# A change to a kernel

A Trainium2 kernel in raw Bass. Each change is traced through the code before it is run; then its result is given, and at the end why.

## The inputs

From the reference program:

~~~python
kernel_name = 'mk_gnn_ffn_d2_gnn_r8_d0b781'
~~~

The reference program's inputs, by name, type and shape:

~~~text
x: float32 [2500, 256]
src: int32 [80000]
dst: int32 [80000]
edge_type_8: int32 [80000]
L0_gnn_basis: float32 [4, 256, 256]
L0_gnn_comp: float32 [8, 4]
L0_gnn_loop_weight: float32 [256, 256]
L0_gnn_bias_param: float32 [256]
L0_ffn_attention_mask: float32 [8, 1, 1, 512]
L0_ffn_wr: float32 [256, 1]
L0_ffn_br: float32 [1]
L0_ffn_w1: float32 [256, 1024]
L0_ffn_b1: float32 [1024]
L0_ffn_w2: float32 [1024, 256]
L0_ffn_b2: float32 [256]
L1_gnn_g0: float32 [256]
L1_gnn_b0: float32 [256]
L1_gnn_W1a: float32 [256, 256]
L1_gnn_b1a: float32 [256]
L1_gnn_g1: float32 [256]
L1_gnn_bt1: float32 [256]
L1_gnn_W1b: float32 [256, 256]
L1_gnn_b1b: float32 [256]
L1_gnn_W2a: float32 [256, 256]
L1_gnn_b2a: float32 [256]
L1_gnn_g2: float32 [256]
L1_gnn_bt2: float32 [256]
L1_gnn_W2b: float32 [256, 256]
L1_gnn_b2b: float32 [256]
L1_ffn_sW1: float32 [256, 256]
L1_ffn_sb1: float32 [256]
L1_ffn_sW2: float32 [256, 128]
L1_ffn_sb2: float32 [128]
L1_ffn_sW3: float32 [128, 256]
L1_ffn_sb3: float32 [256]
L1_ffn_eW1: float32 [4, 256, 128]
L1_ffn_eb1: float32 [4, 128]
L1_ffn_eW2: float32 [4, 128, 64]
L1_ffn_eb2: float32 [4, 64]
L1_ffn_eW3: float32 [4, 64, 256]
L1_ffn_eb3: float32 [4, 256]
L1_ffn_gW: float32 [256, 4]
L1_ffn_gb: float32 [4]
~~~

## The kernel

This version passes the check below. Parts that the changes do not touch are left out, as marked.

~~~python
from contextlib import ExitStack
import concourse.bass as bass
from concourse import mybir
F32 = mybir.dt.float32
BF16 = mybir.dt.bfloat16
I32 = mybir.dt.int32
U16 = mybir.dt.uint16
ALU = mybir.AluOpType
ACT = mybir.ActivationFunctionType
AX = mybir.AxisListType.X
P = 128
N = 2500
D = 256
KD = D // P
E = 80000
TP = 125
NT = N // TP
TG = 4
G = NT // TG
GN = TP * TG
CH = E // P
CJ = CH // TP
U = 4
PRE = U
PAD = PRE + CH + 3 * U
R = 8
NB = 4
H = 1024
HM = H // P
KEEP = 1249
EPS = 1e-5
NE = 4
EH1, EH2 = 128, 64
FAR = 4096.0
EDGE_BANKS = (7, 0, 7)
SPREAD_BANKS = (((7, 0), (0, 0)), ((1, 0), (0, P)))
PARTS = 3
EXACT = 254.0
AB_ACT, AB_DVE = (0, 2, 4), (1, 3)
AB = 5
TB = 8
M3 = ((7, 5, 6), (2, 3, 4))
BLOCKS = [(0, 8), (8, 16), (16, 20)]
class Count:
    def __init__(self, sem):
        self.sem, self.base, self.k, self.reg, self.per = sem, 0, 0, None, 0
    def step(self, ins):
        ins.then_inc(self.sem, 1)
        self.k += 1
        return self.at(self.k)
    def at(self, k):
        return self.base + k if self.reg is None else self.reg * self.per + (self.base + k)
    def enter(self, reg, per):
        self.base, self.k, self.reg, self.per = self.base + self.k, 0, reg, per
    def leave(self, trips):
        assert self.k == self.per, (self.k, self.per)
        self.base, self.k, self.reg = self.base + trips * self.per, 0, None
def gnn_ffn_kernel(nc, a, out, h_table, x_table):
    with ExitStack() as ctx:
        def sb(name, shape, dt=F32):
            return ctx.enter_context(nc.sbuf_tensor(name, shape, dt))
        def sem(name):
            return ctx.enter_context(nc.semaphore(name))
        bank = [ctx.enter_context(nc.psum_tensor(f"bank{i}", [P, 512], F32)) for i in range(8)]
        bank16 = [b[:, :].bitcast(BF16) for b in bank]
        class Area:
            def __init__(self, name, words):
                self.t, self.words, self.n = sb(name, [P, words]), words, 0
            def take(self, words, parts=P, dt=None):
                v = self.t[0:parts, self.n:self.n + words]
                self.n += words
                assert self.n <= self.words, (self.n, self.words)
                return v if dt is None else v.bitcast(dt)
            def anew(self, at=0):
                self.n = at
                return self
        NH = N // 2
        X = sb("X", [TP, NT, D])
# ... lines 79 to 84 left out
        ones = sb("ones", [P, P])
# ... lines 86 to 92 left out
        earlier = sb("earlier", [TP, TG * NE * NE])
# ... lines 94 to 116 left out
        over = sb("over", [TP, NT])
        over_max = sb("over_max", [TP, 1])
        flag = sb("flag", [1, 1], I32)
# ... lines 120 to 145 left out
        AT = adj.anew().take(NT * NH, TP, BF16).rearrange("p (t n) -> p t n", t=NT)
        at_flat = adj.anew().take(NT * NH, TP, BF16)
        XT = rows.anew().take(KD * N).rearrange("p (k n) -> p k n", k=KD)
        mid.anew()
        WB = mid.take(N)
# ... lines 151 to 159 left out
        Y = rows.anew().take(NT * D, TP).rearrange("p (t d) -> p t d", t=NT)
        Ys = mid.anew().take(PARTS * NT * D // 2, TP, BF16).rearrange("p (t s d) -> p t s d", s=PARTS, t=NT)
        ZT = mid.anew(mid.words - KD * N).take(KD * N).rearrange("p (g k n) -> p g k n", g=G, k=KD)
# ... lines 163 to 189 left out
        pair = adj.take(2 * TG * NE * NE, TP).rearrange("p (i n) -> p i n", i=2)
        ld_edges, ld_x0, ld_x, ld_w0 = sem("ld_edges"), sem("ld_x0"), sem("ld_x"), sem("ld_w0")
        ld_small, ld_ffn, ld_gin, ld_moe = sem("ld_small"), sem("ld_ffn"), sem("ld_gin"), sem("ld_moe")
        consts = sem("consts")
        dve_order = sem("dve_order")
        dve_passed, sp_passed, pool_passed = sem("dve_passed"), sem("sp_passed"), sem("pool_passed")
        edges_f, edges_t, edges_ev = sem("edges_f"), sem("edges_t"), sem("edges_ev")
        spread_ok, spread_bc, lohi_ok, lohi_t, rng_ok = (sem(n) for n in (
            "spread_ok", "spread_bc", "lohi_ok", "lohi_t", "rng_ok"))
        ln_var, ln_rstd, ln_nrm, ln_t, ln_ev = (sem(n) for n in (
            "ln_var", "ln_rstd", "ln_nrm", "ln_t", "ln_ev"))
        early_cols = sem("early_cols")
        w0_ok, h_mm, h_act, h_dve, hst_free, h_stored, table_ok = (sem(n) for n in (
            "w0_ok", "h_mm", "h_act", "h_dve", "hst_free", "h_stored", "table_ok"))
        hst_dma = [sem(f"hst_dma{i}") for i in range(2)]
        used, hot, slot_ok = sem("used"), sem("hot"), sem("slot_ok")
        gathered = [sem(f"gathered{u}") for u in range(U)]
        tile_sum, tile_read, a_act, a_dve, over_ok, at_t, at_ev, at_ok = (sem(n) for n in (
            "tile_sum", "tile_read", "a_act", "a_dve", "over_ok", "at_t", "at_ev", "at_ok"))
        split_a, split_d, u_mm, u_act, u_dve = (sem(n) for n in ("split_a", "split_d", "u_mm", "u_act", "u_dve"))
        over_max_ok, over_mm, flag_ok = sem("over_max_ok"), sem("over_mm"), sem("flag_ok")
        few_table, few_dma, few_slot, few_used, few_made, few_sum, few_read, few_t, few_ev, few_xt = (sem(n) for n in (
            "few_table", "few_dma", "few_slot", "few_used", "few_made", "few_sum", "few_read", "few_t", "few_ev", "few_xt"))
        few_landed = [sem(f"few_landed{u}") for u in range(U)]
        wr_ok, wb_mm, wb_ok, diag_ok, x_plus = (sem(n) for n in ("wr_ok", "wb_mm", "wb_ok", "diag_ok", "x_plus"))
        f1, f1e, f2, f2e = sem("f1"), sem("f1e"), sem("f2"), sem("f2e")
        bn_ve_ok, bn_rs_ok, bn_ok, bn_mm, bn_row_ok, y_ok, x_st = (sem(n) for n in (
            "bn_ve_ok", "bn_rs_ok", "bn_ok", "bn_mm", "bn_row_ok", "y_ok", "x_st"))
        c1, c1e, c1s, zs_ok, c2, c2e = (sem(n) for n in ("c1", "c1e", "c1s", "zs_ok", "c2", "c2e"))
        m1, m1e, m2, m2e, mg, mg_ev, mexp, mc, m3, m3e, o_ok, o_st, e2_ones = (sem(n) for n in (
            "m1", "m1e", "m2", "m2e", "mg", "mg_ev", "mexp", "mc", "m3", "m3e", "o_ok", "o_st", "e2_ones"))
        ctx.enter_context(nc.allow_non_contiguous_dma(reason="bias columns and per-tile rows"))
        block = ctx.enter_context(nc.Block())
        LN = {"stage0": 0, "stage1": 1, "stage2": 2, "stage3": 3}
        @block.sync
        def _(sp):
            def node_dma(dst, src, lo, hi, s):
                sp.dma_start(dst(0, lo), src(0, lo)).then_inc(s, 16)
                sp.dma_start(dst(lo, hi), src(lo, hi)).then_inc(s, 16)
            xv = a["x"].rearrange("(t p) d -> p t d", p=TP)
            node_dma(lambda l, h: X[l:h, 0:TG, :], lambda l, h: xv[l:h, 0:TG, :], 112, TP, ld_x0)
            sp.dma_start(comp_bc[:, :], a["L0_gnn_comp"].rearrange("r b -> (r b)").partition_broadcast(P)).then_inc(ld_w0, 16)
            sp.dma_start(basis, a["L0_gnn_basis"].rearrange("b (k p) o -> p b k o", p=P)).then_inc(ld_w0, 16)
            sp.dma_start(W0[:, :, R * D:(R + 1) * D],
                         a["L0_gnn_loop_weight"].rearrange("(k p) o -> p k o", p=P)).then_inc(ld_w0, 16)
            sp.dma_start(bias_row, a["L0_gnn_bias_param"].unsqueeze(0)).then_inc(ld_w0, 16)
            node_dma(lambda l, h: X[l:h, TG:NT, :], lambda l, h: xv[l:h, TG:NT, :], 112, TP, ld_x)
            for i, name in enumerate(("src", "edge_type_8", "dst")):
                v = a[name].rearrange("(p n) -> p n", p=TP)
                node_dma(lambda l, h: edge_i[l:h, i, :], lambda l, h: v[l:h, :], 112, TP, ld_edges)
            hv = h_table.rearrange("(t p r) o -> t p (r o)", p=TP, r=R)
            with sp.Fori(0, NT // 2) as g:
                for u in range(2):
                    sp.wait_ge(h_act, g * 4 + (2 * u + 4))
                    sp.sem_inc(sp_passed, 1)
# ... lines 245 to 251 left out
            sp.sem_inc(table_ok, 1)
            sp.wait_ge(over_ok, 1 + NT)
            sp.wait_ge(at_ev, 2 + len(BLOCKS) * NT)
            sp.dma_start(w1, a["L0_ffn_w1"].rearrange("(k p) n -> p k n", p=P)).then_inc(ld_ffn, 16)
            sp.dma_start(w2, a["L0_ffn_w2"].rearrange("(k p) n -> p k n", p=P)).then_inc(ld_ffn, 16)
            sp.dma_start(b2_row, a["L0_ffn_b2"].unsqueeze(0)).then_inc(ld_ffn, 16)
            sp.wait_ge(f2e, 8 + NT)
            for i, name in enumerate(("L1_gnn_W1a", "L1_gnn_W1b", "L1_gnn_W2a", "L1_gnn_W2b")):
                sp.dma_start(gw[:, i, :, :], a[name].rearrange("(k p) n -> p k n", p=P)).then_inc(ld_gin, 16)
            for dst, name in ((b1b_row, "L1_gnn_b1b"), (b2b_row, "L1_gnn_b2b")):
                sp.dma_start(dst, a[name].unsqueeze(0)).then_inc(ld_gin, 16)
            sp.wait_ge(flag_ok, 1)
            inexact = sp.value_load(flag[0:1, 0:1], min_val=0, max_val=1)
            with sp.If(inexact > 0):
                tv = x_table.rearrange("(t p) o -> p t o", p=TP)
                for layer in range(2):
                    if layer == 0:
                        sp.wait_ge(y_ok, NT)
                    else:
                        sp.wait_ge(c2e, 4 + NT)
                    node_dma(lambda l, h: tv[l:h, :, :], lambda l, h: Y[l:h, :, :], 112, TP, few_dma)
                    sp.wait_ge(few_dma, 32 * (layer + 1))
                    sp.sem_inc(few_table, 1)
            sp.wait_ge(c2e, 4 + 2 * NT)
            moe = [(sW1, a["L1_ffn_sW1"].rearrange("(k p) n -> p k n", p=P)),
                   (sW2, a["L1_ffn_sW2"].rearrange("(k p) n -> p k n", p=P)),
                   (sW3, a["L1_ffn_sW3"]),
                   (eW1, a["L1_ffn_eW1"].rearrange("e (k p) n -> p e k n", p=P)),
                   (eW2, a["L1_ffn_eW2"].rearrange("e p n -> p e n")),
                   (eW3[0:EH2, :, :], a["L1_ffn_eW3"].rearrange("e p n -> p e n")),
                   (eW3[EH2:EH2 + 1, :, :], a["L1_ffn_eb3"].unsqueeze(0)),
                   (gW, a["L1_ffn_gW"].rearrange("(k p) n -> p k n", p=P)),
                   (sb3_row, a["L1_ffn_sb3"].unsqueeze(0)), (gb_row, a["L1_ffn_gb"].unsqueeze(0))]
            for dst, src in moe:
                sp.dma_start(dst, src).then_inc(ld_moe, 16)
            ov = out.rearrange("(t p) d -> p t d", p=TP)
            with sp.Fori(0, G) as g:
                sp.wait_ge(o_ok, g * TG + (TG + 2))
                sp.sem_inc(sp_passed, 1)
                for lo, hi in ((0, 112), (112, TP)):
                    sp.dma_start(ov[lo:hi, bass.ds(g * TG, TG), :], X[lo:hi, bass.ds(g * TG, TG), :]).then_inc(o_st, 16)
            sp.wait_ge(o_st, 32 * G)
        @block.gpsimd
        def _(pool):
            pool.memset(ident[:, :], 0.0).then_inc(consts, 1)
            pool.memset(ones[:, :], 1.0).then_inc(consts, 1)
            pool.memset(zeros[:, :], 0.0).then_inc(consts, 1)
            pool.memset(m_exact[:, :], -EXACT).then_inc(consts, 1)
# ... lines 300 to 318 left out
            pool.affine_select(out=earlier[:, :].rearrange("p (t e j) -> p t e j", t=TG, e=NE),
                               in_=earlier[:, :].rearrange("p (t e j) -> p t e j", t=TG, e=NE),
                               compare_op=ALU.is_gt, fill=0.0, base=0,
                               pattern=[[0, TG], [1, NE], [-1, NE]], channel_multiplier=0).then_inc(consts, 1)
            def ln_root(g, ln):
                pool.wait_ge(ln_var, g + (ln * G + 1))
                pool.tensor_tensor(rstd[:, bass.ds(g * TG, TG)], veps[:, :], half[0:TP, 0:TG], ALU.pow).then_inc(ln_rstd, 1)
            with pool.Fori(0, G) as g:
                ln_root(g, 0)
            def col(dst, name, **kw):
                pool.dma_start(dst, a[name].rearrange("(m p) -> p m", **kw)).then_inc(ld_small, 16)
# ... lines 330 to 354 left out
            with pool.Fori(0, G) as g:
                ln_root(g, 1)
            pool.wait_ge(at_ev, 2 + len(BLOCKS) * NT)
            step = N + TP
            own = at_flat[:, 0:(NT - 1) * step].rearrange("p (t q) -> p t q", q=step)[:, :, 0:TP]
# ... lines 360 to 362 left out
            with pool.Fori(0, G) as g:
                ln_root(g, 2)
            pool.wait_ge(flag_ok, 1)
            inexact = pool.value_load(flag[0:1, 0:1], min_val=0, max_val=1)
            pool.reg_mov(sent, 0)
            for times in range(3):
                pool.wait_ge(bn_ve_ok, 1 + times)
                pool.tensor_tensor(bn_rs[:, :], bn_ve[:, :], half[:, 0:KD], ALU.pow).then_inc(bn_rs_ok, 1)
                if times == 2:
                    break
                with pool.If(inexact > 0):
                    pool.wait_ge(few_table, 1 + times)
                    with pool.Fori(0, NT) as t:
                        first = pool.value_load(rng[0:1, bass.ds(t, 1)], min_val=1, max_val=PRE + CH - 1)
                        end = pool.value_load(rng[0:1, bass.ds(t + NT, 1)], min_val=PRE + 1, max_val=PRE + CH + 2 * U)
                        with pool.Fori(first, end, U) as c:
                            n = pool.snap(sent, min_val=0, max_val=4 * NT * PAD)
                            for u in range(U):
                                pool.wait_ge(few_slot, n + (u + 1))
                                pool.sem_inc(pool_passed, 1)
                                pool.wait_ge(few_table, 1 + times)
                                pool.indirect_dma_start(few_msg[:, u, :], None, x_table,
                                                        bass.IndirectOffsetOnAxis(slot[:, u:u + 1], 0)).then_inc(few_landed[u], 16)
                            pool.reg_add(sent, sent, U)
            pool.wait_ge(ld_moe, 16 * 10)
            pool.memset(e2[EH2:EH2 + 1, :, :], 1.0).then_inc(e2_ones, 1)
            pool.wait_ge(e2_ones, 1)
            with pool.Fori(0, G) as g:
                ln_root(g, 3)
        @block.vector
        def _(dve):
            order = Count(dve_order)
            def link(ins):
                dve.wait_ge(dve_order, order.step(ins))
            def mean_of(g, j):
                return means[:, bass.ds(g * TG + j, 1)]
            def ln_stats(g, ln):
                for j in range(TG):
                    s = order.step(nc.vector.bn_stats(stats[:, j, :], X[:, bass.ds(g * TG + j, 1), :].rearrange("p a d -> p (a d)")))
                dve.wait_ge(dve_order, s)
                dve.sem_inc(dve_passed, 1)
                for j in range(TG):
                    s = order.step(nc.vector.bn_aggr(mv[:, j, :], stats[:, j, :]))
                dve.wait_ge(dve_order, s)
                if ln == 1:
                    dve.wait_ge(ln_rstd, g + ln * G)
                nc.vector.tensor_scalar(veps[:, :], mv[:, :, 1], EPS, None, ALU.add).then_inc(ln_var, 1)
                link(nc.vector.tensor_copy(means[:, bass.ds(g * TG, TG)], mv[:, :, 0]))
            def ln_apply(g, ln):
                dve.wait_ge(ln_rstd, g + (ln * G + 1))
                dve.wait_ge(ln_t, g + (ln * G + 1))
                for j in range(TG):
                    nc.vector.tensor_scalar(nrm[:, j, :], X[:, bass.ds(g * TG + j, 1), :].rearrange("p a d -> p (a d)"),
                                            mean_of(g, j), rstd[:, bass.ds(g * TG + j, 1)], ALU.subtract, ALU.mult).then_inc(ln_nrm, 1)
            def layernorm(g, ln):
                ln_stats(g, ln)
                ln_apply(g, ln)
            LN_STEPS = 2 * TG + 1
# ... lines 421 to 453 left out
            def edge_columns(i):
                dve.wait_ge(edges_t, max(i + 1, 2))
                dst = (src_of, hrow_of, dst_of)[i]
                v = dst[:, PRE:PRE + CH].rearrange("p (q j) -> p j q", j=CJ)
                nc.vector.tensor_copy(v[:, 0:4, :], bank[EDGE_BANKS[i]][:, 0:4 * TP].rearrange("p (j q) -> p j q", j=4)).then_inc(edges_ev, 1)
                nc.vector.tensor_copy(v[:, 4, :], bank[1][:, i * TP:(i + 1) * TP]).then_inc(edges_ev, 1)
            def chunk_limits():
# ... lines 461 to 470 left out
                nc.vector.scalar_tensor_tensor(out=lohi[:, 1:2], in0=lohi[:, 0:1], scalar=float(2 * U + 1), in1=lohi[:, 1:2],
                                               op0=ALU.add, op1=ALU.max).then_inc(lohi_ok, 1)
            def ranges():
                dve.wait_ge(lohi_t, 1)
                link(nc.vector.tensor_copy(lo_row, bank[0][0:1, 0:2 * NT]))
                firsts, ends, skips = (rng[:, i * NT:(i + 1) * NT] for i in range(3))
                link(nc.vector.tensor_tensor(skips, lo_row[:, 0:NT], lo_row[:, NT:2 * NT], ALU.subtract))
                link(nc.vector.tensor_scalar(skips, skips, U - 1, None, ALU.bitwise_and))
                order.step(nc.vector.tensor_scalar(ends, lo_row[:, NT:2 * NT], float(PRE), None, ALU.add))
                link(nc.vector.tensor_scalar(firsts, lo_row[:, 0:NT], float(PRE), None, ALU.add))
                nc.vector.tensor_tensor(firsts, firsts, skips, ALU.subtract).then_inc(rng_ok, 1)
            def stage0(g, more, after=()):
                for j in range(TG):
                    dve.wait_ge(hst_free, g * TG + (j + 1))
# ... lines 485 to 519 left out
                dve.reg_add(made, made, U)
            def read_rows(t):
                dve.wait_ge(tile_sum, t + 1)
                dve.wait_ge(at_t, t * len(BLOCKS) + 1)
                dve.wait_ge(over_ok, t + 1)
                for i in AB_DVE:
                    if i == AB_DVE[1]:
                        xt = X[:, bass.ds(t, 1), :].rearrange("p a d -> p (a d)")
                        nc.vector.tensor_tensor(xt, xt, bank[0][0:TP, 0:D], ALU.add).then_inc(tile_read, 1)
                    nc.vector.tensor_copy(abf[:, i * GN:(i + 1) * GN], bank[1 + i][0:TP, 0:GN]).then_inc(a_dve, 1)
            def hot_tile(t, before):
                first = dve.value_load(rng[0:1, bass.ds(t, 1)], min_val=1, max_val=PRE + CH - 1)
                end = dve.value_load(rng[0:1, bass.ds(t + NT, 1)], min_val=PRE + 1, max_val=PRE + CH + 2 * U)
                hots(t, first, U - 1, t - 1 if before else None)
                with dve.Fori(first + U, end, U) as c:
                    hots(t, c, 0)
            hot_tile(0, False)
            with dve.Fori(1, NT) as t:
                hot_tile(t, True)
            read_rows(NT - 1)
            dve.wait_ge(tile_read, 1 + NT)
            dve.wait_ge(over_ok, 1 + NT)
            nc.vector.tensor_reduce(over_max[:, :], over[:, :], AX, ALU.max).then_inc(over_max_ok, 1)
            dve.wait_ge(ld_small, 16 * 15)
            for k in range(KD):
                nc.vector.tensor_scalar(wr_rep[:, k, :], ones[:, :], wr_col[:, k:k + 1], None, ALU.mult).then_inc(wr_ok, 1)
            def normalise_rows(g):
                ln_apply(g, 1)
                dve.wait_ge(ln_nrm, g * TG + (NT + TG))
                xg = X[:, bass.ds(g * TG, TG), :]
                return order.step(nc.vector.tensor_tensor(xg, xg, nrm, ALU.add))
            ln_stats(0, 1)
            with dve.Fori(0, G - 1) as g:
                order.enter(g, LN_STEPS + 1)
                ln_stats(g + 1, 1)
                normalise_rows(g)
            order.leave(G - 1)
            dve.wait_ge(dve_order, order.at(order.k))
            x_complete = normalise_rows(G - 1)
            dve.wait_ge(over_mm, 1)
            nc.vector.tensor_scalar(flag[:, :], bank[7][0:1, 0:1], 0.0, None, ALU.is_gt).then_inc(flag_ok, 1)
            dve.wait_ge(flag_ok, 1)
            inexact = dve.value_load(flag[0:1, 0:1], min_val=0, max_val=1)
            dve.reg_mov(made, 0)
            dve.wait_ge(wb_ok, 1 + G)
            dve.wait_ge(dve_order, x_complete)
            dve.wait_ge(ln_t, 1 + 2 * G)
            wb_t = WB[0:TP, :].rearrange("p (t q) -> p t q", t=NT)
            diag_t = diag.rearrange("p (t q) -> p t q", t=NT)
            link(nc.vector.tensor_tensor(diag_t, wb_t, ident[0:TP, 0:TP].unsqueeze(1).to_broadcast([TP, NT, TP]), ALU.mult))
            link(nc.vector.tensor_reduce(wcol[:, :], diag_t, AX, ALU.add))
            dve.sem_inc(diag_ok, 1)
            order.step(nc.vector.memset(cnt[:, 0, 0:1], 0.0))
            for t in range(NT):
                at, w = t * TP, wcol[:, t:t + 1]
                if t:
                    dve.wait_ge(dve_order, order.at(order.k - 2))
                    order.step(nc.vector.tensor_scalar(rank_tmp[0][:, 0:at], WB[0:TP, 0:at], w, None, ALU.is_ge, ALU.add,
                                                       accum_out=cnt[:, 0, t:t + 1]))
                    dve.wait_ge(dve_order, order.at(order.k - 2))
                order.step(nc.vector.tensor_scalar(rank_tmp[1][:, at:N], WB[0:TP, at:N], w, None, ALU.is_gt, ALU.add,
# ... lines 581 to 591 left out
            def first_ffn(g, odd):
                for j in range(TG):
                    dve.wait_ge(f2, g * TG + (2 * (j // 2) + 2))
                    xt = X[:, bass.ds(g * TG + j, 1), :].rearrange("p a d -> p (a d)")
                    s = order.step(nc.vector.scalar_tensor_tensor(
                        out=xt, in0=bank[4 + 2 * odd + j // 2][0:TP, j % 2 * D:(j % 2 + 1) * D],
                        scalar=gate_w[:, bass.ds(g * TG + j, 1)], in1=xt, op0=ALU.mult, op1=ALU.add))
                dve.wait_ge(dve_order, s)
                dve.sem_inc(f2e, TG)
                layernorm(g, 2)
            def bn_group(g):
                dve.wait_ge(ln_t, g + (2 * G + 2))
                for k in range(KD):
                    nc.vector.bn_stats(bn_st[:, k, bass.ds(g, 1), :].rearrange("p a s -> p (a s)"),
                                       bank[k][:, 0:GN]).then_inc(ln_ev, 1)
# ... lines 607 to 614 left out
            def bn_affine(i_gamma, i_beta, times):
                for k in range(KD):
                    s = order.step(nc.vector.bn_aggr(bn_mv[:, k, :], bn_st[:, k, :, :].rearrange("p g s -> p (g s)")))
                dve.wait_ge(dve_order, s)
                nc.vector.tensor_scalar(bn_ve[:, :], bn_mv[:, :, 1], EPS, None, ALU.add).then_inc(bn_ve_ok, 1)
                dve.wait_ge(bn_rs_ok, times)
                link(nc.vector.tensor_tensor(bn_sc[:, :], bn_rs[:, :], gin_col[:, i_gamma, :], ALU.mult))
                link(nc.vector.tensor_tensor(bn_ms[:, :], bn_mv[:, :, 0], bn_sc[:, :], ALU.mult))
                link(nc.vector.tensor_tensor(bn_bi[:, :], gin_col[:, i_beta, :], bn_ms[:, :], ALU.subtract))
# ... lines 624 to 626 left out
            for q in range(4):
                v = (bn_sc, bn_bi)[q // 2][:, q % 2:q % 2 + 1]
                nc.vector.tensor_scalar(bn_rep[:, q, :], ones[:, :], v, None, ALU.mult).then_inc(bn_ok, 1)
            dve.wait_ge(bn_mm, 1)
            link(nc.vector.tensor_copy(bn_row, bank[2][0:TP, :]))
            def beyond_first(g, layer):
                n, ts = 2 * G * layer, bass.ds(g * TG, TG)
                if layer:
                    dve.wait_ge(split_d, g * 2 + n)
                dve.wait_ge(split_a, g * 2 + (n + 1))
                nc.vector.tensor_tensor(res, Y[:, ts, :], Ys[:, ts, 0, :], ALU.subtract).then_inc(split_d, 1)
            def beyond_second(g, layer):
                n, ts = 2 * G * layer, bass.ds(g * TG, TG)
                dve.wait_ge(split_d, g * 2 + (n + 1))
                dve.wait_ge(split_a, g * 2 + (n + 2))
                nc.vector.tensor_tensor(Ys[:, ts, 2, :], res, Ys[:, ts, 1, :], ALU.subtract).then_inc(split_d, 1)
# ... lines 643 to 657 left out
            for layer in range(2):
# ... lines 659 to 681 left out
                with dve.Fori(0, G) as g:
                    dve.wait_ge(c1e, g * KD + (layer * KD * G + KD + KD))
                    for k in range(KD):
                        nc.vector.bn_stats(bn_st[:, k, bass.ds(g, 1), :].rearrange("p a s -> p (a s)"),
                                           ZT[:, bass.ds(g, 1), k, :].rearrange("p a n -> p (a n)")).then_inc(c1s, 1)
                dve.wait_ge(c1s, KD * G * (layer + 1))
                bn_affine(3 + 3 * layer, 4 + 3 * layer, 2 + layer)
                dve.sem_inc(bn_ok, 1)
                if layer == 1:
                    with dve.Fori(0, G) as g:
                        for j in range(TG):
                            dve.wait_ge(c2, g * TG + (NT + TG + j + 1))
                            xt = X[:, bass.ds(g * TG + j, 1), :].rearrange("p a d -> p (a d)")
                            nc.vector.scalar_tensor_tensor(out=xt, in0=bank[4 + j][0:TP, 0:D], scalar=0.0, in1=xt,
                                                           op0=ALU.max, op1=ALU.add).then_inc(c2e, 1)
                else:
                    def next_rows(g, behind):
                        for j in range(TG):
                            if j == 2 and behind:
                                beyond_first(g - 1, 1)
                            dve.wait_ge(c2, g * TG + (TG + j + 1))
                            nc.vector.tensor_scalar(Y[:, bass.ds(g * TG + j, 1), :].rearrange("p a d -> p (a d)"),
                                                    bank[4 + j][0:TP, 0:D], 0.0, None, ALU.max).then_inc(c2e, 1)
                        if behind:
                            beyond_second(g - 1, 1)
# ... lines 707 to 710 left out
                    beyond_second(G - 1, 1)
            dve.wait_ge(c2e, 4 + 2 * NT)
            def v3(i):
                return small[:, i, :].rearrange("p (t e) -> p t e", t=TG)
            def over_e(col):
                return col.unsqueeze(2).to_broadcast([TP, TG, NE])
            layernorm(0, 3)
            def second_ffn(g, more):
                if more:
                    layernorm(g + 1, 3)
                dve.wait_ge(mg, g + 1)
                logits = bank[7][0:TP, 0:TG * NE].rearrange("p (t e) -> p t e", t=TG)
                link(nc.vector.tensor_reduce(gred[:, 0, :], logits, AX, ALU.max))
                nc.vector.tensor_tensor(v3(0), logits, over_e(gred[:, 0, :]), ALU.subtract).then_inc(mg_ev, 1)
                dve.wait_ge(mexp, g * 2 + 1)
                link(nc.vector.tensor_reduce(gred[:, 1, :], v3(1), AX, ALU.add))
                link(nc.vector.reciprocal(gred[:, 2, :], gred[:, 1, :]))
# ... lines 728 to 737 left out
                link(nc.vector.tensor_reduce(gred[:, 3, :], v3(2), AX, ALU.max))
                nc.vector.tensor_tensor(v3(5), v3(2), over_e(gred[:, 3, :]), ALU.subtract).then_inc(mg_ev, 1)
                dve.wait_ge(mexp, g * 2 + 2)
                link(nc.vector.tensor_tensor(v3(6), v3(6), v3(4), ALU.mult))
                link(nc.vector.tensor_reduce(gred[:, 1, :], v3(6), AX, ALU.add))
                link(nc.vector.reciprocal(gred[:, 2, :], gred[:, 1, :]))
                link(nc.vector.tensor_tensor(v3(7), v3(6), over_e(gred[:, 2, :]), ALU.mult))
                for j in range(TG):
                    xt = X[:, bass.ds(g * TG + j, 1), :].rearrange("p a d -> p (a d)")
                    dve.wait_ge(m3, g * TG + (j + 1))
                    shared, first, second = M3[j % 2]
                    link(nc.vector.tensor_tensor(xt, xt, bank[shared][0:TP, 0:D], ALU.add))
                    for e in range(NE):
# ... lines 751 to 755 left out
                        else:
                            ins.then_inc(o_ok, 1)
            with dve.Fori(0, G - 1) as g:
                order.enter(g, LN_STEPS + GATE_STEPS + TG * 4)
# ... lines 760 to 763 left out
        def _(act):
            def ln_copy(g, ln, dst):
                act.wait_ge(ln_t, g + (ln * G + 2))
                for k in range(KD):
                    nc.scalar.activation(dst(k), bank[k][:, 0:GN], ACT.Copy).then_inc(ln_ev, 1)
            EARLY = (TG - 1) * TP
            def keep_early(g):
                act.wait_ge(ln_t, g + 2)
                for k in range(KD):
                    nc.scalar.activation(pT0[:, k, 0:EARLY], bank[k][:, 0:EARLY], ACT.Copy).then_inc(early_cols, 1)
            def keep_late(g):
                for k in range(KD):
                    nc.scalar.activation(pT0[:, k, EARLY:GN], bank[k][:, EARLY:GN], ACT.Copy).then_inc(ln_ev, 1)
            keep_early(0)
            keep_late(0)
            def stage0(g, more):
                for j in range(TG):
                    if j == TG - 1 and more:
                        keep_early(g + 1)
                    act.wait_ge(hst_free, g * TG + (j + 1))
                    for b in (0, 1):
                        act.wait_ge(h_mm, g * (5 * TG) + (5 * j + b + 1))
                        nc.scalar.activation(hst[:, j % 2, b * 512:(b + 1) * 512], bank[2 + b][0:TP, :], ACT.Copy).then_inc(h_act, 1)
                if more:
                    act.wait_ge(h_mm, g * (5 * TG) + 5 * TG)
                    keep_late(g + 1)
# ... lines 790 to 793 left out
            with act.Fori(0, NT) as t:
                act.wait_ge(tile_sum, t + 1)
                act.wait_ge(at_t, t * len(BLOCKS) + 1)
                act.wait_ge(over_ok, t + 1)
                for i in AB_ACT:
                    nc.scalar.activation(abf[:, i * GN:(i + 1) * GN], bank[1 + i][0:TP, 0:GN], ACT.Copy).then_inc(a_act, 1)
                for b, (lo, hi) in enumerate(BLOCKS):
                    act.wait_ge(at_t, t * len(BLOCKS) + (b + 2))
                    nc.scalar.activation(AT[:, lo:hi, bass.ds(t * TP, TP)],
                                         bank16[6 + b % 2][0:TP, :].rearrange("p (s n) -> p s n", n=P)[:, 0:hi - lo, 0:TP],
                                         ACT.Copy).then_inc(at_ev, 1)
                act.wait_ge(a_act, t * 3 + 6)
                act.wait_ge(a_dve, t * 2 + 4)
                nc.scalar.activation(over_junk, abf, ACT.Relu, bias=m_exact[0:TP, :],
                                     accum_out=over[:, bass.ds(t, 1)]).then_inc(over_ok, 1)
            act.wait_ge(ld_small, 16 * 15)
            with act.Fori(0, G) as g:
                ln_copy(g, 1, lambda k: XT[:, k, bass.ds(g * GN, GN)])
                act.wait_ge(wb_mm, g + 1)
                nc.scalar.activation(WB[:, bass.ds(g * GN, GN)], bank[2][:, 0:GN], ACT.Identity, bias=br_col[:, :]).then_inc(wb_ok, 1)
            with act.Fori(0, G) as g:
                act.wait_ge(diag_ok, 1)
                for m in range(HM):
                    act.wait_ge(f1, g * HM + (m + 1))
                    nc.scalar.activation(hT[:, m, :], bank[(m + 2) % 4][:, 0:GN], ACT.Gelu_apprx_tanh,
                                         bias=b1_col[:, m:m + 1]).then_inc(f1e, 1)
            act.wait_ge(flag_ok, 1)
            inexact = act.value_load(flag[0:1, 0:1], min_val=0, max_val=1)
            def first_part(g, layer):
                ts = bass.ds(g * TG, TG)
                if layer == 0:
                    act.wait_ge(y_ok, g * TG + TG)
                else:
                    act.wait_ge(c2e, g * TG + (TG + 4))
                nc.scalar.activation(Ys[:, ts, 0, :], Y[:, ts, :], ACT.Copy).then_inc(split_a, 1)
            def second_part(g, layer):
                n, ts = 2 * G * layer, bass.ds(g * TG, TG)
                act.wait_ge(split_d, g * 2 + (n + 1))
                nc.scalar.activation(Ys[:, ts, 1, :], res, ACT.Copy).then_inc(split_a, 1)
# ... lines 833 to 857 left out
                def activate(g, behind=()):
                    for h in range(2):
                        act.wait_ge(c2, g * TG + (layer * NT + 2 * h + 2))
                        for k in range(KD):
                            half_z = ZT[:, bass.ds(g, 1), k, h * GN // 2:(h + 1) * GN // 2].rearrange("p a n -> p (a n)")
                            nc.scalar.activation(zs[:, h, k, :], half_z, ACT.Relu,
                                                 bias=bn_bi[:, k:k + 1], scale=bn_sc[:, k:k + 1]).then_inc(zs_ok, 1)
                        if behind:
                            behind[h](g - 1, 1)
# ... lines 867 to 876 left out
            def second_ffn(g, more):
                for m in range(6):
                    act.wait_ge(m1, g * 6 + (m + 1))
                    dst, bias = (s1[:, m, :], sb1_col[:, m:m + 1]) if m < 2 else (e1[:, m - 2, :], eb1_col[:, m - 2:m - 1])
                    nc.scalar.activation(dst, bank[(5, 6)[m % 2]][:, 0:GN], ACT.Relu, bias=bias).then_inc(m1e, 1)
                act.wait_ge(mg_ev, g * 2 + 1)
                nc.scalar.activation(small[:, 1, :], small[:, 0, :], ACT.Exp).then_inc(mexp, 1)
                if more:
                    ln_copy(g + 1, 3, lambda k: pT3[:, k, :])
                act.wait_ge(mg_ev, g * 2 + 2)
                nc.scalar.activation(small[:, 6, :], small[:, 5, :], ACT.Exp).then_inc(mexp, 1)
                for m in range(5):
                    act.wait_ge(m2, g * 5 + (m + 1))
                    src = bank[(5, 6)[m % 2]]
                    if m == 0:
                        nc.scalar.activation(s2, src[:, 0:GN], ACT.Relu, bias=sb2_col[:, :]).then_inc(m2e, 1)
                    else:
                        nc.scalar.activation(e2[0:EH2, m - 1, :], src[0:EH2, 0:GN], ACT.Relu,
                                             bias=eb2_col[:, m - 1:m]).then_inc(m2e, 1)
            with act.Fori(0, G - 1) as g:
                second_ffn(g, True)
            second_ffn(G - 1, False)
        @block.tensor
        def _(pe):
# ... lines 901 to 924 left out
            def ln_transposes(g, ln, ev_before):
                pe.wait_ge(ln_nrm, g * TG + (ln * NT + TG))
                if ev_before is not None:
                    pe.wait_ge(ln_ev, ev_before)
                for k in range(KD):
                    for j in range(TG):
                        last = nc.tensor.transpose(bank[k][:, j * TP:(j + 1) * TP], nrm[:, j, k * P:(k + 1) * P], ident[0:TP, 0:TP])
                last.then_inc(ln_t, 1)
            def edge_columns(i):
                pe.wait_ge(edges_f, 1)
                pe.wait_ge(ln_ev, 2 * KD)
                if i == 2:
                    pe.wait_ge(edges_ev, 4)
                for j in range(CJ):
                    dst = bank[EDGE_BANKS[i]][:, j * TP:(j + 1) * TP] if j < CJ - 1 else bank[1][:, i * TP:(i + 1) * TP]
                    last = nc.tensor.transpose(dst, edge_f[:, i, j * P:(j + 1) * P], ident[0:TP, 0:TP])
                last.then_inc(edges_t, 1)
            def spread_limits():
                pe.wait_ge(edges_ev, 6)
                pe.wait_ge(ln_ev, G * KD)
                pe.wait_ge(spread_ok, 2)
                for i in range(2):
                    for (b, at), lo, hi in zip(SPREAD_BANKS[i], (0, 512), (512, CH)):
                        last = mm(bank[b][0:NT, at:at + hi - lo], ones[0:TP, 0:NT], spread[:, i, lo:hi], start=True, stop=True)
                last.then_inc(spread_bc, 1)
            def limits_to_row():
                pe.wait_ge(lohi_ok, 1)
                for i in range(2):
                    last = mm(bank[0][0:1, i * NT:(i + 1) * NT], lohi[:, i:i + 1], ident[0:NT, 0:NT], start=True, stop=True)
                last.then_inc(lohi_t, 1)
            def stage0(g, more, after=()):
                pe.wait_ge(early_cols, g * KD + KD)
                for j in range(TG):
# ... lines 958 to 980 left out
            stage0(0, True)
            stage0(1, True, ((0, edge_columns, 0), (0, edge_columns, 1), (1, edge_columns, 2), (1, pe.wait_ge, edges_ev, 6)))
            with pe.Fori(2, G - 1) as g:
                stage0(g, True)
# ... lines 985 to 1006 left out
            def counters():
                return (pe.snap(summed, min_val=1, max_val=4 * NT * PAD),
                        pe.snap(landed, min_val=16, max_val=4 * 16 * NT * PAD))
            def count_round():
                pe.reg_add(summed, summed, U)
                pe.reg_add(landed, landed, 16)
            def transpose_rows(t, banks):
                pe.wait_ge(a_act, t * 3 + 6)
                pe.wait_ge(a_dve, t * 2 + 4)
                for b in banks:
                    lo, hi = BLOCKS[b]
                    pe.wait_ge(at_ev, t * len(BLOCKS) + (b + 1))
                    for s in range(lo, hi):
                        last = nc.tensor.transpose(bank16[6 + b % 2][0:TP, (s - lo) * P:(s - lo) * P + TP],
                                                   abf[:, s * TP:(s + 1) * TP], ident16[0:TP, 0:TP])
                    last.then_inc(at_t, 1)
            def tile(t, before):
                first = pe.value_load(rng[0:1, bass.ds(t, 1)], min_val=1, max_val=PRE + CH - 1)
                end = pe.value_load(rng[0:1, bass.ds(t + NT, 1)], min_val=PRE + 1, max_val=PRE + CH + 2 * U)
                skip = pe.value_load(rng[0:1, bass.ds(t + 2 * NT, 1)], min_val=0, max_val=U - 1)
                n, l = counters()
                chunk(t, 0, n, l, new=True)
                for u in range(1, U):
                    with pe.If(skip < u):
                        chunk(t, u, n, l)
                    with pe.Else():
                        pe.wait_ge(hot, (n - 1) * 3 + (3 * u + 3))
                        pe.wait_ge(gathered[u], l)
                        mm(bank[0][:, 0:2], zeros[:, :], zeros[:, 0:2], start=False, stop=True, skip_group_check=True).then_inc(used, 1)
                count_round()
                if before:
                    transpose_rows(t - 1, (0, 1))
                def whole_round():
                    n, l = counters()
                    for u in range(U):
                        chunk(t, u, n, l)
                    count_round()
                whole_round()
                if before:
                    transpose_rows(t - 1, (2,))
                with pe.Fori(first + 2 * U, end, U):
                    whole_round()
                mm(bank[0][:, 0:2], zeros[:, :], zeros[:, 0:2], start=False, stop=True, skip_group_check=True).then_inc(tile_sum, 1)
            pe.wait_ge(h_act, 2 + 2 * NT)
            pe.wait_ge(h_dve, 3 + 3 * NT)
            tile(0, False)
            with pe.Fori(1, NT) as t:
                tile(t, True)
            transpose_rows(NT - 1, (0, 1, 2))
            pe.wait_ge(over_max_ok, 1)
            pe.wait_ge(at_ev, 2 + len(BLOCKS) * NT)
            mm(bank[7][0:1, 0:1], over_max[:, :], ones[0:TP, 0:1], start=True, stop=True).then_inc(over_mm, 1)
            pe.wait_ge(wr_ok, KD)
            with pe.Fori(0, G) as g:
                ln_transposes(g, 1, g * KD + KD * G)
                pe.wait_ge(ln_ev, g * KD + (KD * G + KD))
                pe.wait_ge(wb_ok, g + 1)
                for k in range(KD):
                    last = mm(bank[2][:, 0:GN], wr_rep[:, k, :], XT[:, k, bass.ds(g * GN, GN)], start=(k == 0), stop=(k == KD - 1))
                last.then_inc(wb_mm, 1)
            pe.wait_ge(flag_ok, 1)
            inexact = pe.value_load(flag[0:1, 0:1], min_val=0, max_val=1)
            pe.reg_mov(summed, 1)
            pe.reg_mov(landed, 16)
            pe.wait_ge(wb_ok, 1 + G)
            pe.wait_ge(ld_ffn, 48)
            pe.wait_ge(ld_small, 16 * 15)
            def first_ffn(g, odd, before):
                for m in range(HM):
                    if m == 2 and before:
                        pe.wait_ge(ln_ev, g * KD + (2 * KD * G - KD))
                    pe.wait_ge(f1e, g * HM + (m + 1))
                    for k in range(KD):
                        last = mm(bank[(m + 2) % 4][:, 0:GN], w1[:, k, m * P:(m + 1) * P], XT[:, k, bass.ds(g * GN, GN)],
                                  start=(k == 0), stop=(k == KD - 1))
                    last.then_inc(f1, 1)
                pe.wait_ge(f1e, g * HM + (HM + 4))
                for j in range(TG):
                    pe.wait_ge(f2e, g * TG + (2 * (j // 2) + 2))
                    o = bank[4 + 2 * odd + j // 2][0:TP, j % 2 * D:(j % 2 + 1) * D]
                    for m in range(HM):
                        mm(o, hT[:, m, j * TP:(j + 1) * TP], w2[:, m, :], start=(m == 0), stop=False)
                    mm(o, ones[0:1, 0:TP], b2_row, start=False, stop=True).then_inc(f2, 1)
                if before:
                    ln_transposes(g - 1, 2, None)
            first_ffn(0, 0, False)
            with pe.Fori(0, (G - 1) // 2) as pair_no:
                first_ffn(pair_no * 2 + 1, 1, True)
                first_ffn(pair_no * 2 + 2, 0, True)
            ln_transposes(G - 1, 2, 3 * KD * G - KD)
            pe.wait_ge(bn_ok, 4)
            for q in range(4):
                last = mm(bank[2][0:TP, q * P:(q + 1) * P], bn_rep[:, q, 0:TP], ident[:, :], start=True, stop=True)
            last.then_inc(bn_mm, 1)
            pe.wait_ge(ld_gin, 96)
            for layer in range(2):
                def few_round(new):
                    n = pe.snap(summed, min_val=1, max_val=4 * NT * PAD)
                    l = pe.snap(landed, min_val=16, max_val=4 * 16 * NT * PAD)
                    for u in range(U):
                        pe.wait_ge(few_made, n + u)
                        pe.wait_ge(few_landed[u], l)
                        mm(bank[0][:, 0:D], few_hot[:, u, :], few_msg[:, u, :], start=new and u == 0, stop=True,
                           skip_group_check=True).then_inc(few_used, 1)
                    pe.reg_add(summed, summed, U)
                    pe.reg_add(landed, landed, 16)
                with pe.If(inexact > 0):
                    pe.wait_ge(ln_ev, 3 * KD * G)
                    with pe.Fori(0, NT) as t:
                        first = pe.value_load(rng[0:1, bass.ds(t, 1)], min_val=1, max_val=PRE + CH - 1)
                        end = pe.value_load(rng[0:1, bass.ds(t + NT, 1)], min_val=PRE + 1, max_val=PRE + CH + 2 * U)
                        pe.wait_ge(few_read, t + (layer * NT + 1))
                        few_round(True)
                        with pe.Fori(first + U, end, U):
                            few_round(False)
                        mm(bank[0][:, 0:2], zeros[:, :], zeros[:, 0:2], start=False, stop=True,
                           skip_group_check=True).then_inc(few_sum, 1)
                        pe.wait_ge(few_read, t + (layer * NT + 2))
# ... lines 1125 to 1129 left out
                with pe.Else():
                    pe.wait_ge(split_d, layer * 2 * G + 2)
                    pe.wait_ge(at_ok, 2)
                    for f in range(KD):
                        def neighbours(s, start):
                            for part in range(PARTS):
                                for i in range(AB):
                                    if start and part == 0:
                                        if f == 0 and i == 4 and layer == 1:
                                            pe.wait_ge(c2e, 4 + NT)
                                        if f == 1 and i >= 3:
                                            pe.wait_ge(u_act, layer * 6 + 1)
# ... lines 1142 to 1163 left out
                with pe.Fori(0, G) as g:
                    for j in range(TG):
                        if j % 2 == 0:
                            pe.wait_ge(zs_ok, g * (2 * KD) + (layer * 2 * KD * G + (j // 2 + 1) * KD))
                        pe.wait_ge(c2e, g * TG + (layer * NT + j + 1))
                        o = bank[4 + j][0:TP, 0:D]
                        for k in range(KD):
                            mm(o, zs[:, j // 2, k, j % 2 * TP:(j % 2 + 1) * TP], gw[:, 2 * layer + 1, k, :], start=(k == 0), stop=False)
                        mm(o, ones[0:1, 0:TP], (b1b_row, b2b_row)[layer], start=False, stop=True).then_inc(c2, 1)
            pe.wait_ge(ld_moe, 16 * 10)
            pe.wait_ge(e2_ones, 1)
            ln_transposes(0, 3, 3 * KD * G)
            def second_ffn(g, more):
                pe.wait_ge(ln_ev, g * KD + (3 * KD * G + KD))
                pe.wait_ge(o_ok, g * TG + 1)
                for j in range(TG):
                    o = bank[7][0:TP, j * NE:(j + 1) * NE]
                    for k in range(KD):
                        mm(o, pT3[:, k, j * TP:(j + 1) * TP], gW[:, k, :], start=(k == 0), stop=False)
                    last = mm(o, ones[0:1, 0:TP], gb_row, start=False, stop=True)
                last.then_inc(mg, 1)
                for m in range(6):
                    pe.wait_ge(m1e, g * 6 + (m + 1))
                    for k in range(KD):
                        w = sW1[:, k, m * P:(m + 1) * P] if m < 2 else eW1[:, m - 2, k, :]
                        last = mm(bank[(5, 6)[m % 2]][:, 0:GN], w, pT3[:, k, :], start=(k == 0), stop=(k == KD - 1))
                    last.then_inc(m1, 1)
                if more:
                    ln_transposes(g + 1, 3, g * KD + (3 * KD * G + KD))
                pe.wait_ge(m1e, g * 6 + 8)
                for m in range(5):
                    if m >= 2:
                        pe.wait_ge(m2e, g * 5 + (m - 1))
                    if m == 0:
                        for k in range(KD):
                            last = mm(bank[5][:, 0:GN], sW2[:, k, :], s1[:, k, :], start=(k == 0), stop=(k == KD - 1))
                    else:
                        last = mm(bank[(5, 6)[m % 2]][0:EH2, 0:GN], eW2[:, m - 1, :], e1[:, m - 1, :], start=True, stop=True)
                    last.then_inc(m2, 1)
                pe.wait_ge(m2e, g * 5 + 5)
                pe.wait_ge(mg_ev, g * 2 + 1)
                for j in range(TG):
                    shared, first, second = M3[j % 2]
                    pe.wait_ge(o_ok, g * TG + (j + 1))
                    o = bank[shared][0:TP, 0:D]
                    mm(o, s2[:, j * TP:(j + 1) * TP], sW3, start=True, stop=False)
                    mm(o, ones[0:1, 0:TP], sb3_row, start=False, stop=True)
                    for e in range(NE):
                        last = mm(bank[(first, second)[e // 2]][0:TP, (e % 2) * D:(e % 2 + 1) * D], e2[:, e, j * TP:(j + 1) * TP],
                                  eW3[:, e, :], start=True, stop=True)
                    last.then_inc(m3, 1)
            with pe.Fori(0, G - 1) as g:
                second_ffn(g, True)
            second_ffn(G - 1, False)
GATE_STEPS = 15
_INS = ["x", "src", "dst", "edge_type_8", "L0_gnn_basis", "L0_gnn_comp", "L0_gnn_loop_weight", "L0_gnn_bias_param",
# ... lines 1220 to 1224 left out
def kernel(**inputs):
# ... lines 1226 to 1231 left out
    for name in _INS:
        v = _np.ascontiguousarray(inputs[name])
        arrays[f"in_{name}"] = v
        args[name] = nc.dram_tensor(f"in_{name}", v.shape, _mybir.dt.from_np(v.dtype), kind="ExternalInput").ap()
    out = nc.dram_tensor("out_dram", (N, D), _mybir.dt.float32, kind="ExternalOutput").ap()
    h_table = nc.dram_tensor("h_table", (N * R, D), _mybir.dt.float32, kind="Internal").ap()
    x_table = nc.dram_tensor("x_table", (N, D), _mybir.dt.float32, kind="Internal").ap()
# ... lines 1239 to 1242 left out
~~~

## The check

Each version is built for the chip and then run in the instruction-level simulator with its race detector on. The run must end, and the outputs must be finite and agree with the reference within bounds. A version can fail by a data race, a semaphore race, a deadlock, NaN or inf, wrong values, a read of memory that it has not written, or a refusal by the build. The simulator fills memory that was never written with NaN and refuses most reads of bytes that still belong to an earlier tile.

## Change 1, to the kernel above

~~~diff
--- before.py
+++ after.py
@@ -211,16 +211,15 @@
         few_table, few_dma, few_slot, few_used, few_made, few_sum, few_read, few_t, few_ev, few_xt = (sem(n) for n in (
             "few_table", "few_dma", "few_slot", "few_used", "few_made", "few_sum", "few_read", "few_t", "few_ev", "few_xt"))
         few_landed = [sem(f"few_landed{u}") for u in range(U)]
-        wr_ok, wb_mm, wb_ok, diag_ok, x_plus = (sem(n) for n in ("wr_ok", "wb_mm", "wb_ok", "diag_ok", "x_plus"))
+        wr_ok, wb_mm, wb_ok, diag_ok = (sem(n) for n in ("wr_ok", "wb_mm", "wb_ok", "diag_ok"))
         f1, f1e, f2, f2e = sem("f1"), sem("f1e"), sem("f2"), sem("f2e")
         bn_ve_ok, bn_rs_ok, bn_ok, bn_mm, bn_row_ok, y_ok, x_st = (sem(n) for n in (
             "bn_ve_ok", "bn_rs_ok", "bn_ok", "bn_mm", "bn_row_ok", "y_ok", "x_st"))
         c1, c1e, c1s, zs_ok, c2, c2e = (sem(n) for n in ("c1", "c1e", "c1s", "zs_ok", "c2", "c2e"))
-        m1, m1e, m2, m2e, mg, mg_ev, mexp, mc, m3, m3e, o_ok, o_st, e2_ones = (sem(n) for n in (
-            "m1", "m1e", "m2", "m2e", "mg", "mg_ev", "mexp", "mc", "m3", "m3e", "o_ok", "o_st", "e2_ones"))
+        m1, m1e, m2, m2e, mg, mg_ev, mexp, m3, o_ok, o_st, e2_ones = (sem(n) for n in (
+            "m1", "m1e", "m2", "m2e", "mg", "mg_ev", "mexp", "m3", "o_ok", "o_st", "e2_ones"))
         ctx.enter_context(nc.allow_non_contiguous_dma(reason="bias columns and per-tile rows"))
         block = ctx.enter_context(nc.Block())
-        LN = {"stage0": 0, "stage1": 1, "stage2": 2, "stage3": 3}
         @block.sync
         def _(sp):
             def node_dma(dst, src, lo, hi, s):
@@ -272,7 +271,7 @@
                     node_dma(lambda l, h: tv[l:h, :, :], lambda l, h: Y[l:h, :, :], 112, TP, few_dma)
                     sp.wait_ge(few_dma, 32 * (layer + 1))
                     sp.sem_inc(few_table, 1)
-            sp.wait_ge(c2e, 4 + 2 * NT)
+            sp.wait_ge(c1s, 2 * KD * G)
             moe = [(sW1, a["L1_ffn_sW1"].rearrange("(k p) n -> p k n", p=P)),
                    (sW2, a["L1_ffn_sW2"].rearrange("(k p) n -> p k n", p=P)),
                    (sW3, a["L1_ffn_sW3"]),
@@ -384,10 +383,12 @@
                                 pool.indirect_dma_start(few_msg[:, u, :], None, x_table,
                                                         bass.IndirectOffsetOnAxis(slot[:, u:u + 1], 0)).then_inc(few_landed[u], 16)
                             pool.reg_add(sent, sent, U)
+            ln_root(0, 3)
+            pool.wait_ge(ln_rstd, 3 * G + 1)
             pool.wait_ge(ld_moe, 16 * 10)
             pool.memset(e2[EH2:EH2 + 1, :, :], 1.0).then_inc(e2_ones, 1)
             pool.wait_ge(e2_ones, 1)
-            with pool.Fori(0, G) as g:
+            with pool.Fori(1, G) as g:
                 ln_root(g, 3)
         @block.vector
         def _(dve):
@@ -538,8 +539,6 @@
                 hot_tile(t, True)
             read_rows(NT - 1)
             dve.wait_ge(tile_read, 1 + NT)
-            dve.wait_ge(over_ok, 1 + NT)
-            nc.vector.tensor_reduce(over_max[:, :], over[:, :], AX, ALU.max).then_inc(over_max_ok, 1)
             dve.wait_ge(ld_small, 16 * 15)
             for k in range(KD):
                 nc.vector.tensor_scalar(wr_rep[:, k, :], ones[:, :], wr_col[:, k:k + 1], None, ALU.mult).then_inc(wr_ok, 1)
@@ -556,6 +555,8 @@
             order.leave(G - 1)
             dve.wait_ge(dve_order, order.at(order.k))
             x_complete = normalise_rows(G - 1)
+            dve.wait_ge(over_ok, 1 + NT)
+            nc.vector.tensor_reduce(over_max[:, :], over[:, :], AX, ALU.max).then_inc(over_max_ok, 1)
             dve.wait_ge(over_mm, 1)
             nc.vector.tensor_scalar(flag[:, :], bank[7][0:1, 0:1], 0.0, None, ALU.is_gt).then_inc(flag_ok, 1)
             dve.wait_ge(flag_ok, 1)
@@ -1053,9 +1054,6 @@
             with pe.Fori(1, NT) as t:
                 tile(t, True)
             transpose_rows(NT - 1, (0, 1, 2))
-            pe.wait_ge(over_max_ok, 1)
-            pe.wait_ge(at_ev, 2 + len(BLOCKS) * NT)
-            mm(bank[7][0:1, 0:1], over_max[:, :], ones[0:TP, 0:1], start=True, stop=True).then_inc(over_mm, 1)
             pe.wait_ge(wr_ok, KD)
             with pe.Fori(0, G) as g:
                 ln_transposes(g, 1, g * KD + KD * G)
@@ -1064,10 +1062,9 @@
                 for k in range(KD):
                     last = mm(bank[2][:, 0:GN], wr_rep[:, k, :], XT[:, k, bass.ds(g * GN, GN)], start=(k == 0), stop=(k == KD - 1))
                 last.then_inc(wb_mm, 1)
-            pe.wait_ge(flag_ok, 1)
-            inexact = pe.value_load(flag[0:1, 0:1], min_val=0, max_val=1)
-            pe.reg_mov(summed, 1)
-            pe.reg_mov(landed, 16)
+            pe.wait_ge(over_max_ok, 1)
+            pe.wait_ge(at_ev, 2 + len(BLOCKS) * NT)
+            mm(bank[7][0:1, 0:1], over_max[:, :], ones[0:TP, 0:1], start=True, stop=True).then_inc(over_mm, 1)
             pe.wait_ge(wb_ok, 1 + G)
             pe.wait_ge(ld_ffn, 48)
             pe.wait_ge(ld_small, 16 * 15)
@@ -1090,6 +1087,10 @@
                 if before:
                     ln_transposes(g - 1, 2, None)
             first_ffn(0, 0, False)
+            pe.wait_ge(flag_ok, 1)
+            inexact = pe.value_load(flag[0:1, 0:1], min_val=0, max_val=1)
+            pe.reg_mov(summed, 1)
+            pe.reg_mov(landed, 16)
             with pe.Fori(0, (G - 1) // 2) as pair_no:
                 first_ffn(pair_no * 2 + 1, 1, True)
                 first_ffn(pair_no * 2 + 2, 0, True)
~~~

### Trace

1. Hunks, in order.
- H1: drops the semaphores `x_plus`, `mc`, `m3e` and the dict `LN`.
- H2: SP's wait before the ten `moe` DMAs (`ld_moe`) goes from `c2e >= 44` to `c1s >= 2*KD*G = 20`. It touches sW1..gb_row.
- H3: Pool peels `ln_root(0, 3)` ahead of the `ld_moe` wait, adds `ln_rstd >= 16`, and starts its loop at 1. It touches `rstd`, `veps`, `e2`.
- H4, H5: DVE's `over_ok` wait and `over_max` reduce move behind `normalise_rows(G - 1)`.
- H6, H7: PE's waits on `over_max_ok` and `at_ev`, and the matmul into `bank[7][0:1, 0:1]`, move behind the `ln_transposes(g, 1, ...)` loop.
- H8: PE's `flag_ok` wait, `value_load` and two `reg_mov` move behind `first_ffn(0, 0, False)`.

2. H1. No printed line uses `x_plus`, `mc`, `m3e` or `LN`. Lines 581 to 591 and 751 to 755 are left out and are not guessed at.

3. H2. `c1s` rises by KD = 2 per group, 10 per layer, so 20 follows the last `bn_stats` of layer 1 on `ZT`. That final count was already met by `dve.wait_ge(c1s, KD * G * (layer + 1))`. What still runs after 20 and before `c2e` = 44? ACT `activate` reads `ZT`, `bn_sc`, `bn_bi` and writes `zs`. PE reads `zs`, `gw[:, 3]`, `b2b_row`. DVE runs `bn_affine`, for which Pool writes `bn_rs`, and then updates `X`. Do the moe weights alias any of these? Their allocation is in lines 163 to 189, left out. `AT` is finished by then, because `ZT` is complete. `Y` and `Ys` are inputs of the aggregation, upstream of `ZT`. The printed lines show no overlap, and the question stays open. No cycle arises: `c1s` does not depend on `ld_moe`.

4. H3. `ln_root(0, 3)` waits `ln_var >= 16`. That comes from `layernorm(0, 3)`, which follows `dve.wait_ge(c2e, 4 + 2 * NT)`. It raises `ln_rstd` from 15 to 16, and Pool waits for 16. The `e2` memset therefore still follows `c2e` = 44, the order that SP's old wait used to supply through `ld_moe`. The loop runs g = 1..4 with waits 17..20. `ln_stats(0, 3)` needs nothing from Pool, so PE's `e2_ones` wait is reachable.

5. H4, H5. The reduce still waits `over_ok >= 21` before reading `over`, and only this reduce writes `over_max` in the printed code. PE's loop needs `ln_nrm` up to 40, and `normalise_rows(4)` supplies that before the reduce. DVE then waits `over_mm`, which PE issues after the loop. The loop's other waits (`ln_ev`, `wb_ok`) come from ACT, which needs neither the flag nor `over_max` there. No deadlock.

6. H6, the waits that leave the front of the loop. The old `over_max_ok` wait told PE that DVE had passed `tile_read >= 21`. `wr_ok >= 2` is raised after that same DVE wait, so the read of `bank[0]` in `read_rows(19)` stays ordered before the transposes. Banks 1 and 2: `transpose_rows(19)` waits `a_act >= 63` and `a_dve >= 42`, covering every copy out of `bank[1 + i]`. The loop writes banks 0, 1, 2 only, and the `AT` copies read `bank16[6]` and `bank16[7]`. PE's own writes are closed.

7. H6, what those waits gave other engines. `WB = mid.take(N)` and `XT = rows.anew()...` reuse areas. ACT writes both, in its loop after the tile loop. The last readers on ACT of tile-stage memory are the three `AT` copies and the Relu over `abf` (`over_ok` = 21), which also writes `over_junk`. Before the change, ACT's wait `ln_t >= g + G + 2` inherited `over_ok >= 21` (via `over_max_ok`) and `at_ev >= 62` through PE. After the change, `ln_t` = 7 inherits `a_act` 63, `a_dve` 42, `at_ev >= 57 + 3 = 60` and `tile_read`, but no longer `over_ok` 21 or `at_ev` 62. ACT has no printed wait on `over_ok` 21 before `ln_copy(0, 1)`. If `abf` or `over_junk` shares bytes with `XT[:, :, 0:500]`, only ACT's queue order remains. The Trainium skill's page "PSUM — Partial Sum Buffer" calls ScalarE's queue strict FIFO, which is issue order, not completion. Where `abf` and `over_junk` lie is left out.

8. The same loss on DVE. `ln_apply(0, 1)` writes `nrm` [125, 4, 256]. It used to follow `over_ok >= 21`. Now DVE knows `tile_read` 21, and from `read_rows(19)` only `at_t >= 58` and `over_ok >= 20`, which cover tile 18. PE's transposes of `abf` for tile 19 and ACT's Relu may still run. A shared area between `nrm` and `abf` or `over_junk` would be a cross-engine race. These allocations are not printed either. `stats`, `mv`, `veps` and `means` are indexed as in stage 0, and `X` is covered by `tile_read`.

9. H7. The matmul into `bank[7]` keeps `at_ev >= 62`, so ACT's read of `bank16[7]` (block 1) is complete. `over_max` [125, 1] and `ones[0:TP, 0:1]` are SBUF fp32 operands, and the output is in PSUM. DVE reads after `over_mm >= 1`. Its neighbours write bank 2 before and after, a different bank, so `start=True` clears no open group.

10. H8. The old `flag_ok` wait stood before all of `first_ffn`. It meant that DVE had read `bank[7][0:1, 0:1]`. Which banks does `first_ffn(0, 0, False)` write? The first part writes `(m + 2) % 4`: 2, 3, 0, 1. The second part, with odd = 0, writes 4 and 5. Bank 7 first appears with odd = 1, j = 2: 4 + 2 + 1 = 7. That is in the loop, behind the moved wait. Bank 2 is covered by `wb_ok >= 6`. Banks 0 and 1 were last read by `ln_copy(4, 1)`, and `pe.wait_ge(ln_ev, g * KD + (KD * G + KD))` at g = 4 is 20, which covers it. Banks 3, 4, 5 were last read in the tile stage, covered by `a_act` and `a_dve`.

11. H8, progress and registers. With m = 0..3 met by the counts of the passing code, later m need `f1e` from ACT. ACT waits `diag_ok`, which DVE raises after `flag_ok`, and `flag_ok` needs only `over_mm`, already issued. No cycle. `summed`, `landed` and `inexact` are used only in the later `layer` loop. `first_ffn` does not touch them, and they are set before the `Fori`. `w1` and `w2` are loaded behind SP's unchanged `over_ok` and `at_ev` waits.

12. Weighing. No printed line shows a fault certain on every schedule, and every PSUM reuse closes on a wait. The riskiest printed access is the write of `bank[7]` in `first_ffn(1, 1, True)` against DVE's flag read, closed by the moved `pe.wait_ge(flag_ok, 1)`. The possible faults all rest on unprinted allocations. First in time is `nrm` or `XT` against `abf` and `over_junk` (steps 7, 8), then the early `moe` DMAs (step 3). Each of these overlaps would be a data race. On the printed lines the forecast is a pass, with moderate confidence.

Verdict before the run: it passes the check (chance of passing: 60 in 100).

### Result

The version passed the check.

## Why change 1 passed

A near version failed with a data race:

~~~text
RaceCondition: Serialization hazard (Pool instruction with Q7 core 4 writing SBUF partitions 64-79 then Pool instruction with Q7 core 0 writing SBUF partitions 64-79): the earlier instruction is Pool instruction #734 and engine Pool is only synchronized with Pool instructions through #733 when the current instruction issues; two Q7 cores both reading, or both writing, the same 16 SBUF partitions at the same time can corrupt data and hang the Pool engine (seen on trn2 hardware). Make the Pool engine wait for the earlier instruction's completion before it issues the current one.
Earlier instruction:
[cut]
~~~

From that version to this one:

~~~diff
--- before.py
+++ after.py
@@ -212,14 +212,13 @@
             "few_table", "few_dma", "few_slot", "few_used", "few_made", "few_sum", "few_read", "few_t", "few_ev", "few_xt"))
         few_landed = [sem(f"few_landed{u}") for u in range(U)]
-        wr_ok, wb_mm, wb_ok, diag_ok, x_plus = (sem(n) for n in ("wr_ok", "wb_mm", "wb_ok", "diag_ok", "x_plus"))
+        wr_ok, wb_mm, wb_ok, diag_ok = (sem(n) for n in ("wr_ok", "wb_mm", "wb_ok", "diag_ok"))
         f1, f1e, f2, f2e = sem("f1"), sem("f1e"), sem("f2"), sem("f2e")
         bn_ve_ok, bn_rs_ok, bn_ok, bn_mm, bn_row_ok, y_ok, x_st = (sem(n) for n in (
             "bn_ve_ok", "bn_rs_ok", "bn_ok", "bn_mm", "bn_row_ok", "y_ok", "x_st"))
         c1, c1e, c1s, zs_ok, c2, c2e = (sem(n) for n in ("c1", "c1e", "c1s", "zs_ok", "c2", "c2e"))
-        m1, m1e, m2, m2e, mg, mg_ev, mexp, mc, m3, m3e, o_ok, o_st, e2_ones = (sem(n) for n in (
-            "m1", "m1e", "m2", "m2e", "mg", "mg_ev", "mexp", "mc", "m3", "m3e", "o_ok", "o_st", "e2_ones"))
+        m1, m1e, m2, m2e, mg, mg_ev, mexp, m3, o_ok, o_st, e2_ones = (sem(n) for n in (
+            "m1", "m1e", "m2", "m2e", "mg", "mg_ev", "mexp", "m3", "o_ok", "o_st", "e2_ones"))
         ctx.enter_context(nc.allow_non_contiguous_dma(reason="bias columns and per-tile rows"))
         block = ctx.enter_context(nc.Block())
-        LN = {"stage0": 0, "stage1": 1, "stage2": 2, "stage3": 3}
         @block.sync
         def _(sp):
@@ -386,4 +385,5 @@
                             pool.reg_add(sent, sent, U)
             ln_root(0, 3)
+            pool.wait_ge(ln_rstd, 3 * G + 1)
             pool.wait_ge(ld_moe, 16 * 10)
             pool.memset(e2[EH2:EH2 + 1, :, :], 1.0).then_inc(e2_ones, 1)
~~~

The weakest place is Pool's peeled `ln_root(0, 3)` and its new neighbour. The `tensor_tensor` writes `rstd[:, 0:4]`; `X` and `over` have TP = 125 partitions, and the instruction's input `half[0:TP, 0:TG]` spans the same 125 from partition 0 (the allocation of `rstd` is not printed). The next Pool compute instruction is `pool.memset(e2[EH2:EH2 + 1, :, :], 1.0)`, on partition 64 alone. Q7 cores are counted from the operand's start partition: core 4 writes partitions 64-79 in the first, core 0 in the second.

The rule comes from the message: two cores writing the same 16 partitions at once can corrupt data or hang Pool, even for different tensors. The Trainium skill's "GPSIMD Engine Reference" agrees that consecutive Pool instructions do not hold cores back from each other.

`pool.wait_ge(ln_rstd, 3 * G + 1)` closes it: three stages of 5 give 15, and 16 is the peeled instruction's completion. The near version lacks this line; the message's instruction text is cut, but the added wait stands between exactly these two Pool compute instructions, and their cores 4 and 0 match the message. `ld_moe` does not help, since it follows only `c1s` = 20.

In the original kernel the Pool compute instruction before the memset was the third `bn_rs` write, complete through `bn_rs_ok`, `c2e` = 44 and `ld_moe`. The following `ln_root` stays behind `e2_ones`.

On a chip. No chip run of this version is shown, and a pass in the simulator leaves that open.

The trace in hindsight. The pass was reached without the real cause. Step 4 quoted the deciding wait and counted 16 correctly, but credited it only with keeping the memset behind `c2e` = 44, which `ln_var >= 16` already gives. The hazard between the two Pool neighbours on partitions 64-79 was missed, so step 12 ranked the `bank[7]` write as riskiest.

Step 11 is false as worded in one place: `summed` and `landed` are also used earlier, by `counters` and `count_round` in the tile stage. Its claim holds only for the values set by the moved `reg_mov` lines.

Steps 2, 3, 7 and 8 rested on left-out lines. The pass settles them for the simulator: no left-out line needed the dropped names, and no race was reported for the early `moe` DMAs or for `nrm`, `XT`, `WB` against `abf` and `over_junk`.

To carry over. When a Pool compute instruction is moved next to another whose operand starts at a different partition, count the Q7 cores from each start partition.
